# A change to a kernel

A Trainium2 kernel in raw Bass. Each change is traced through the code before it is run; then its result is given, and at the end why.

## The inputs

From the reference program:

~~~python
kernel_name = 'mk_adj_preln_d2_adj_512_130db9'
_drawn_inputs = setup_inputs
def setup_inputs(seed: int = 0):
    np.random.seed(seed)
    _w = jnp.asarray
    def _rec_inputs():
        import jax
        import jax.numpy as jnp
        _gk = jax.random.key(seed)
        x = 7.22e-05 + 1 * jax.random.normal(jax.random.fold_in(_gk, 1), (64, 256, 512), jnp.float32)
        _a = jax.random.bernoulli(jax.random.fold_in(_gk, 2), 0.125, (64, 256, 256))
        _a = jnp.logical_or(_a, jnp.swapaxes(_a, -1, -2))
        _a = jnp.logical_or(_a, jnp.eye(256, dtype=bool))
        _af = _a.astype(jnp.float32)
        _af = _af * jax.random.uniform(jax.random.fold_in(_gk, 3), (64, 256, 256), jnp.float32, 0.05, 1)
        adj = _af
        return x, adj
    x, adj = _rec_inputs()
    def _L0_gnn_setup():
        import jax, jax.numpy as jnp
        import numpy as np
        B, N, D = (8, 2048, 512)
        key = jax.random.key(seed)
        ks = jax.random.split(key, 8)
        scale = 0.5 / np.sqrt(D)
        x = jax.random.normal(ks[0], (B, N, D), dtype=jnp.float32)
        adj = jax.random.uniform(ks[1], (B, N, N), dtype=jnp.float32)
        Wq_w = jax.random.normal(ks[2], (D, D), dtype=jnp.float32) * scale
        Wk_w = jax.random.normal(ks[3], (D, D), dtype=jnp.float32) * scale
        Wv_w = jax.random.normal(ks[4], (D, D), dtype=jnp.float32) * scale
        Wq_b = jnp.zeros((D,), dtype=jnp.float32)
        Wk_b = jnp.zeros((D,), dtype=jnp.float32)
        Wv_b = jnp.zeros((D,), dtype=jnp.float32)
        return {'x': x, 'adj': adj, 'Wq_w': Wq_w, 'Wq_b': Wq_b, 'Wk_w': Wk_w, 'Wk_b': Wk_b, 'Wv_w': Wv_w, 'Wv_b': Wv_b}
    _L0_gnn_all = _L0_gnn_setup()
    _L0_gnn_in = {k: v for k, v in _L0_gnn_all.items() if k in ('Wq_w', 'Wq_b', 'Wk_w', 'Wk_b', 'Wv_w', 'Wv_b', )}
    del _L0_gnn_all
    def _L1_gnn_setup():
        import jax, jax.numpy as jnp
        import numpy as np
        EPS = 1e-06
        key = jax.random.key(seed)
        k1, k2, k3 = jax.random.split(key, 3)
        B, N, F, O = (8, 4096, 512, 512)
        x = jax.random.normal(k1, (B, N, F), dtype=jnp.float32)
        adj = jax.random.uniform(k2, (B, N, N), dtype=jnp.float32)
        W = jax.random.normal(k3, (O, 2 * F), dtype=jnp.float32) * (1.0 / np.sqrt(2 * F))
        return {'x': x, 'adj': adj, 'W': W}
    _L1_gnn_all = _L1_gnn_setup()
    _L1_gnn_in = {k: v for k, v in _L1_gnn_all.items() if k in ('W', )}
    del _L1_gnn_all
    return {
        "x": x,
        "adj": adj,
        "L0_gnn_Wq_w": _L0_gnn_in["Wq_w"],
        "L0_gnn_Wq_b": _L0_gnn_in["Wq_b"],
        "L0_gnn_Wk_w": _L0_gnn_in["Wk_w"],
        "L0_gnn_Wk_b": _L0_gnn_in["Wk_b"],
        "L0_gnn_Wv_w": _L0_gnn_in["Wv_w"],
        "L0_gnn_Wv_b": _L0_gnn_in["Wv_b"],
        "L1_gnn_W": _L1_gnn_in["W"],
    }
def setup_inputs(seed=0):
    import zlib
    import numpy as np
    out = dict(_drawn_inputs(seed))
    spreads = {'L0_gnn_Wq_b': (0.0, 0.1), 'L0_gnn_Wk_b': (0.0, 0.1), 'L0_gnn_Wv_b': (0.0, 0.1)}
    factors = {}
    for name, (base, spread) in spreads.items():
        noise = np.random.default_rng([zlib.crc32(name.encode()), seed]).standard_normal(out[name].shape)
        drawn = base * np.exp(spread * noise) if base else spread * noise
        out[name] = jnp.asarray(drawn.astype(out[name].dtype))
    for name, factor in factors.items():
        out[name] = (out[name] * factor).astype(out[name].dtype)
    return out
~~~

## The kernel

This version passes the check below. Parts that the changes do not touch are left out, as marked.

~~~python
from contextlib import ExitStack
import concourse.bass as bass
from concourse import mybir
F32 = mybir.dt.float32
F32R = mybir.dt.float32r
I32 = mybir.dt.int32
ALU = mybir.AluOpType
ACT = mybir.ActivationFunctionType
AX_X = mybir.AxisListType.X
P = 128
LN_EPS = 1e-5
DEG_EPS = 1e-6
Q = 32
A11, A12, S1, S3, S2, A22, S4 = range(1, 8)
T3, T1, T2, T4, B22, B21, B11 = range(1, 8)
PRODUCTS = (A11, A12, S1, S2, S3, A22, S4)
WEIGHTS = (B11, B21, T1, T2, T3, T4, B22)
ROUNDS = 2
PER_PAIR = len(PRODUCTS) * ROUNDS
X_BANK, Y_BANK, Z_BANK = (4, 2), (5, 6), (7, 3)
KP_BANK, V_BANK, SCORE_BANK = (5, 6, 2, 7), (3, 7, 0, 1), (0, 1)
AZ_BANK, AV_BANK, SUM_BANK = (1, 0, 4, 2), (3, 1, 0, 4), 7
LAST_AZ_BANK, LAST_AV_BANK, LAST_SUM_BANK = (1, 0, 7, 3), (5, 3, 7, 1), 6
TR_BANK, U_BANK, BIAS_BANK = (4, 5, 6, 7), 4, 0
def products_done(p, r):
    return ROUNDS * p + r + 1
def gnn_layers(nc, x, x_t, adj, adj_t, wq, bq, wk, bk, wv_t, bv, w1_t, out):
    graphs, nodes, dim = x.shape
    G = 2
    PAIRS = graphs // G
    NT = nodes // P
    T = G * NT
    DT = dim // P
    N = T * P
# ... lines 35 to 39 left out
    turned_d = nc.dram_tensor("turned_store", (2, G, P // Q, Q, P // Q, DT * NT * Q), F32, kind="Internal").ap()
    n_d = nc.dram_tensor("n_store", (2, P, DT, dim), F32, kind="Internal").ap()
    t_d = nc.dram_tensor("t_store", (2, P, DT, dim), F32, kind="Internal").ap()
    with ExitStack() as ctx:
        def sb(name, shape, dt=F32):
            return ctx.enter_context(nc.sbuf_tensor(name, shape, dt))
        def sem(name):
            return ctx.enter_context(nc.semaphore(name))
# ... lines 48 to 51 left out
        mix_h[T1], mix_l[T1] = n_h[:, 0:2, :], n_l[:, 0:2, :]
        mix_h[T2], mix_l[T2] = n_h[:, 2:4, :], n_l[:, 2:4, :]
        hT_h, hT_l = sb("hT_h", [P, DT, N], F32R), sb("hT_l", [P, DT, N], F32R)
        with nc.sbuf_tensor("g_full", [P, 2, 2, N], F32) as g_full:
            wz_raw = (g_full[:, 0], g_full[:, 1])
            u2 = (g_full[:, 0, 1, :], g_full[:, 1, 1, :])
        g_h, g_l = sb("g_h", [P, 2, N], F32R), sb("g_l", [P, 2, N], F32R)
        part_h = {A11: g_h[:, 0, :], A12: g_h[:, 1, :], S4: g_h[:, 0, :],
                  S1: hT_h[:, 0, :], S2: hT_h[:, 1, :], S3: hT_h[:, 2, :], A22: hT_h[:, 3, :]}
        part_l = {A11: g_l[:, 0, :], A12: g_l[:, 1, :], S4: g_l[:, 0, :],
                  S1: hT_l[:, 0, :], S2: hT_l[:, 1, :], S3: hT_l[:, 2, :], A22: hT_l[:, 3, :]}
        kz_h, kz_l = sb("kz_h", [P, 4, 512], F32R), sb("kz_l", [P, 4, 512], F32R)
        v_h, v_l = sb("v_h", [P, T, dim], F32R), sb("v_l", [P, T, dim], F32R)
        w_h, w_l = sb("w_h", [P, G, NT, nodes], F32R), sb("w_l", [P, G, NT, nodes], F32R)
        at_h, at_l = sb("at_h", [P, T, nodes], F32R), sb("at_l", [P, T, nodes], F32R)
        x_in = sb("x_in", [P, T, dim])
        xb = sb("xb", [P, T, dim])
        x1 = sb("x1", [P, T, dim])
        h = sb("h", [P, T, dim])
        y = sb("y", [P, dim])
        adjT = sb("adjT", [P, T, nodes])
        p0 = sb("p0", [P, ROUNDS, dim])
        p0_copy = (p0[:, 0], p0[:, 1])
        w = sb("w", [P, G, NT, nodes])
        ha1 = tuple(w[:, r, :, :].rearrange("p t n -> p (t n)") for r in range(ROUNDS))
        adj_in = w[:, :, :, :].rearrange("p g t n -> p (g t) n")
        wb_parts = w[:, :, :, :].rearrange("p g t n -> p g (t n)")
        blocks = sb("blocks", [P, Q // 8, DT, NT, Q])
        turned = sb("turned", [P, G, P // Q, DT, NT, Q])
        adj_last = blocks[:, :, :, :, :].rearrange("p j c t b -> p (j c t b)").rearrange("p (t n) -> p t n", n=nodes)
        turned_w = turned[:, :, :, :, :, :].rearrange("p g i c t b -> p (g i c t b)").rearrange("p (t o) -> p t o", o=dim)
        wh_raw = (x1[:, 0:2, :], x1[:, 2:4, :])
        mix_raw = {B11: wz_raw[0], B21: wz_raw[1], B22: wh_raw[1], T3: wb_parts, T1: wh_raw[0], T2: wh_raw[1], T4: wz_raw[1]}
        at_w = tuple(a[:, :, :].rearrange("p t n -> p (t n)").rearrange("p (k o) -> p k o", o=dim) for a in (at_h, at_l))
        kz_w = (kz_h[:, 0:2, :], kz_l[:, 0:2, :])
        ident = sb("ident", [P, P])
        diagonal = sb("diagonal", [P, P], I32)
        BLOCKS = N // Q
        block_sums = ident[:, 0:BLOCKS]
        beside = ident[0:Q, BLOCKS:5 * BLOCKS].rearrange("c (k n) -> c k n", n=BLOCKS)
        inverses = ident[0:Q, 5 * BLOCKS:7 * BLOCKS].rearrange("c (k n) -> c k n", n=BLOCKS)
        ones = sb("ones", [P, 2], F32R)
        minus_half = sb("minus_half", [P, NT])
        bv_b = sb("bv_b", [P, dim])
        u_b = sb("u_b", [P, dim])
        bq_c, bk_c = sb("bq_c", [P, DT]), sb("bk_c", [P, DT])
        kp_bias = sb("kp_bias", [P, DT])
        bqk = sb("bqk", [P, 1])
        key_bias = sb("key_bias", [P, T])
        stats = [sb(f"stats{n}", [P, T, 6]) for n in range(2)]
        mean_var = [sb(f"mean_var{n}", [P, T, 2]) for n in range(2)]
        var_eps = [sb(f"var_eps{n}", [P, T]) for n in range(2)]
        mean_sum = [sb(f"mean_sum{n}", [P, T]) for n in range(2)]
        rs = [sb(f"rs{n}", [P, 2, T]) for n in range(2)]
        half_rstd = [sb(f"half_rstd{n}", [P, T]) for n in range(2)]
        deg, deg_inv = sb("deg", [P, T]), sb("deg_inv", [P, T])
        sums, sum_inv = sb("sums", [P, T]), sb("sum_inv", [P, T])
        bank = [ctx.enter_context(nc.psum_tensor(f"bank{b}", [P, 512], F32)) for b in range(8)]
        wqk_loaded = [sem(f"wqk_loaded{o}") for o in range(DT)]
        bias_loaded, bv_loaded = sem("bias_loaded"), sem("bv_loaded")
        wv_loaded, wz_loaded, wh_loaded = sem("wv_loaded"), sem("wz_loaded"), sem("wh_loaded")
        consts, ident_zero, ident_done = sem("consts"), sem("ident_zero"), sem("ident_done")
        diagonal_done = sem("diagonal_done")
        parts_done, setup_psum = sem("parts_done"), sem("setup_psum")
        n_high, n_split = sem("n_high"), sem("n_split")
        n_stored, n_loaded = sem("n_stored"), [sem(f"n{k}_loaded") for k in range(2)]
        t_stored, t_loaded = sem("t_stored"), [sem(f"t{k + 1}_loaded") for k in range(2)]
        u_done, bias_columns_done = sem("u_done"), sem("bias_columns_done")
        wv_high, wv_split = sem("wv_high"), sem("wv_split")
        mixed, mix_high, mix_split = sem("mixed"), sem("mix_high"), sem("mix_split")
        b_high, b_split, t2_split = sem("b_high"), sem("b_split"), sem("t2_split")
        x_loaded, adj_loaded, adjT_loaded = sem("x_loaded"), sem("adj_loaded"), sem("adjT_loaded")
        h_turned, g_turned = sem("h_turned"), sem("g_turned")
        h_stored, g_stored = [sem(f"h_stored{g}") for g in range(G)], [sem(f"g_stored{g}") for g in range(G)]
        h_moved, g_moved = [sem(f"h_moved{g}") for g in range(G)], [sem(f"g_moved{g}") for g in range(G)]
        out_stored = [sem(f"out_stored{t}") for t in range(T)]
        stats_done = [sem(f"stats_done{n}") for n in range(2)]
        aggr_done = [sem(f"aggr_done{n}") for n in range(2)]
        moments_done = [sem(f"moments_done{n}") for n in range(2)]
        rstd_done = [sem(f"rstd_done{n}") for n in range(2)]
        shift_done = [sem(f"shift_done{n}") for n in range(2)]
        h_done = [sem(f"h_done{n}") for n in range(2)]
        key_bias_done, xb_done = sem("key_bias_done"), sem("xb_done")
        deg_done = sem("deg_done")
        first_psum, first_high, first_split = sem("first_psum"), sem("first_high"), sem("first_split")
        hT_high, hT_split = sem("hT_high"), sem("hT_split")
        combined, part_high, part_split = sem("combined"), sem("part_high"), sem("part_split")
        at_high, at_split = sem("at_high"), sem("at_split")
        kp_half, kp_psum, kp_high, kp_split = sem("kp_half"), sem("kp_psum"), sem("kp_high"), sem("kp_split")
        v_psum, v_high, v_split = sem("v_psum"), sem("v_high"), sem("v_split")
        p_psum, z_summed = sem("p_psum"), sem("z_summed")
        p0_copied, u2_copied, u3_copied = sem("p0_copied"), sem("u2_copied"), sem("u3_copied")
        ha1_done, ha0_done = sem("ha1_done"), sem("ha0_done")
        z_high, z_split = sem("z_high"), sem("z_split")
        score_psum, exp_done = sem("score_psum"), sem("exp_done")
        w_done, w_high, w_split, w_summed = sem("w_done"), sem("w_high"), sem("w_split"), sem("w_summed")
        sum_taken = sem("sum_taken")
        w_turned, blocks_summed, sums_beside = sem("w_turned"), sem("blocks_summed"), sem("sums_beside")
        sums_inverted, sums_spread = sem("sums_inverted"), sem("sums_spread")
        sum_psum, sum_inv_done = sem("sum_psum"), sem("sum_inv_done")
        av_psum, x1_done = sem("av_psum"), sem("x1_done")
        az_psum, y_done, x2_done = sem("az_psum"), sem("y_done"), sem("x2_done")
        rectified, last_x2 = sem("rectified"), sem("last_x2")
        def steps(engine, first_step, step, last_step, final_step):
            first_step()
            step(1)
            with engine.Fori(2, PAIRS - 1) as i:
                step(i)
            last_step(PAIRS - 1)
            final_step(PAIRS)
        def is_first(i):
            return isinstance(i, int) and i == 1
        def turned_tile(t):
            return turned[:, t // NT, :, :, t % NT, :].rearrange("p i c b -> p c i b")
        def by_blocks(transposed, t):
            return transposed[:, :, t * P:(t + 1) * P].rearrange("p c (i b) -> p c i b", b=Q)
        def quarter(g, k):
            return turned[:, g, :, 2 * k:2 * k + 2, :, :].rearrange("p i c t b -> p i (c t) b")
        def is_last(j):
            return isinstance(j, int) and j == PAIRS - 1
        def staged(j):
            place = xb[:, 0, :] if is_last(j) else y[:, :]
            return place.rearrange("p (i k b) -> p i k b", i=P // Q, b=Q)
        def part_source(j, m):
            return {A11: quarter(0, 0), A12: quarter(0, 1), A22: quarter(1, 1), S3: quarter(1, 0)}.get(m, staged(j))
        def part_blocks(part):
            return part.rearrange("p (k i b) -> p i k b", i=P // Q, b=Q)
        def split_w(engine, i, g):
            engine.wait_ge(w_high, G * i + g + 1)
            engine.tensor_tensor(w_l[:, g], w[:, g], w_h[:, g].bitcast(F32), ALU.subtract).then_inc(w_split, 1)
        def fold_w(engine, i, g):
            engine.wait_ge(w_split, G * i + g + 1)
            engine.tensor_tensor(w[:, g, 0, :], w[:, g, 0, :], w[:, g, 1, :], ALU.add).then_inc(w_summed, 1)
        block = ctx.enter_context(nc.Block())
        @block.sync
        def _(sp):
            def load_x(i):
                sp.dma_start(x_in[:, :, :], x_d[i]).then_inc(x_loaded, 16)
            def load_adjT(i):
                sp.dma_start(adjT[:, :, :], adjT_d[i]).then_inc(adjT_loaded, 16)
            def store_blocks(k, g, blocks_done, count, stored):
                sp.wait_ge(blocks_done, count)
                sp.dma_start(turned_d[k, g].rearrange("i a j n -> (i a) (j n)"),
                             blocks[:, :, :, :, :].rearrange("p j c t b -> p (j c t b)")).then_inc(stored[g], 16)
            def load_turned(k, g, moved):
                for jj in range(P // Q):
                    sp.dma_start(turned[jj * Q:(jj + 1) * Q, g].rearrange("a i c t b -> a i (c t b)"),
                                 turned_d[k, g, :, :, jj].rearrange("i a n -> a i n")).then_inc(moved[g], 16)
            def move_g(j):
                for g in range(G):
                    store_blocks(1, g, g_turned, T * j + NT * (g + 1), g_stored)
                    sp.wait_ge(g_stored[g], 16 * (j + 1))
                    load_turned(1, g, g_moved)
            def store_t(k):
                sp.wait_ge(*((mix_split, T1) if k == 0 else (t2_split, 1)))
                hi, lo = (at_w, kz_w)[k]
                sp.dma_start(t_d[0, :, 2 * k:2 * k + 2, :], hi.bitcast(F32)).then_inc(t_stored, 16)
                sp.dma_start(t_d[1, :, 2 * k:2 * k + 2, :], lo.bitcast(F32)).then_inc(t_stored, 16)
            def load_t(k):
                half = slice(2 * k, 2 * k + 2)
                sp.dma_start(n_h[:, half, :].bitcast(F32), t_d[0, :, half, :]).then_inc(t_loaded[k], 16)
                sp.dma_start(n_l[:, half, :].bitcast(F32), t_d[1, :, half, :]).then_inc(t_loaded[k], 16)
            def load_n(j, p):
                half = slice(2 * (p - 2), 2 * (p - 1))
                sp.wait_ge(p_psum, PER_PAIR * j + products_done(p, 1))
                sp.dma_start(n_h[:, half, :].bitcast(F32), n_d[0, :, half, :]).then_inc(n_loaded[p - 2], 16)
                sp.dma_start(n_l[:, half, :].bitcast(F32), n_d[1, :, half, :]).then_inc(n_loaded[p - 2], 16)
            def load_adj(i):
                sp.wait_ge(w_turned, i)
                sp.dma_start(adj_in, adj_d[i]).then_inc(adj_loaded, 16)
            def store_out(j, src):
                for t in range(T):
                    sp.wait_ge(x2_done, T * j + t + 1)
                    sp.dma_start(out_d[j, t], src[:, t, :]).then_inc(out_stored[t], 16)
            for o in range(DT):
                rows = slice(o * P, (o + 1) * P)
                sp.dma_start(x1[:, o, :], wq[rows]).then_inc(wqk_loaded[o], 16)
                sp.dma_start(xb[:, o, :], wk[rows]).then_inc(wqk_loaded[o], 16)
                if o == 0:
                    load_x(0)
                if o == 1:
                    sp.dma_start(bq_c[:, :], bq.rearrange("(t p) -> p t", p=P),
                                 allow_slow_non_contiguous=True).then_inc(bias_loaded, 16)
                    sp.dma_start(bk_c[:, :], bk.rearrange("(t p) -> p t", p=P),
                                 allow_slow_non_contiguous=True).then_inc(bias_loaded, 16)
            sp.dma_start(bv_b[:, :], bv.rearrange("(a d) -> a d", a=1).to_broadcast([P, dim])).then_inc(bv_loaded, 16)
            sp.dma_start(turned_w, wv_t.rearrange("(t p) o -> p t o", p=P)).then_inc(wv_loaded, 16)
            for k in range(2):
                sp.dma_start(wz_raw[k], w1_t[dim:2 * dim].rearrange("(t p) o -> p t o", p=P)[:, 2 * k:2 * k + 2, :]
                             ).then_inc(wz_loaded, 16)
            load_adjT(0)
            sp.wait_ge(setup_psum, DT)
            sp.wait_ge(parts_done, 2 * DT + 1)
            sp.dma_start(x1[:, :, :], w1_t[0:dim].rearrange("(t p) o -> p t o", p=P)).then_inc(wh_loaded, 16)
            sp.wait_ge(xb_done, T)
            load_x(1)
            def first_step():
                store_blocks(0, 0, h_turned, NT, h_stored)
                sp.wait_ge(h_stored[0], 16)
                load_turned(0, 0, h_moved)
                store_blocks(0, 1, h_turned, T, h_stored)
                store_t(0)
                sp.wait_ge(h_stored[1], 16)
                load_turned(0, 1, h_moved)
                store_t(1)
                sp.wait_ge(w_split, G)
                sp.dma_start(adj_in, adj_d[0]).then_inc(adj_loaded, 16)
                sp.wait_ge(n_split, DT)
                sp.dma_start(n_d[0], n_h[:, :, :].bitcast(F32)).then_inc(n_stored, 16)
                sp.dma_start(n_d[1], n_l[:, :, :].bitcast(F32)).then_inc(n_stored, 16)
                sp.wait_ge(at_split, 1)
                load_adjT(1)
            def step(i):
                j = i - 1
                if is_first(i):
                    sp.wait_ge(n_stored, 32)
                    sp.wait_ge(t_stored, 64)
                sp.wait_ge(kp_half, i + 1)
                load_t(0)
                sp.wait_ge(xb_done, T * (i + 1))
                load_x(i + 1)
                move_g(j)
                sp.wait_ge(kp_psum, DT * (i + 1))
                load_t(1)
                store_blocks(0, 0, h_turned, T * i + NT, h_stored)
                load_n(j, 2)
                load_n(j, 3)
                store_blocks(0, 1, h_turned, T * (i + 1), h_stored)
                load_turned(0, 0, h_moved)
                sp.wait_ge(h_stored[1], 16 * (i + 1))
                load_turned(0, 1, h_moved)
                store_out(j, x1)
                load_adj(i)
                sp.wait_ge(at_split, i + 1)
                load_adjT(i + 1)
            def last_step(i):
                j = i - 1
                sp.wait_ge(kp_half, i + 1)
                load_t(0)
                move_g(j)
                sp.wait_ge(kp_psum, DT * (i + 1))
                load_t(1)
                move_g(i)
                sp.dma_start(adj_last, adj_d[i]).then_inc(adj_loaded, 16)
                store_out(j, x1)
            def final_step(i):
                j = i - 1
                for t in range(T):
                    sp.wait_ge(*((last_x2, t + 1) if t < NT else (x2_done, T * j + t - NT + 1)))
                    sp.dma_start(out_d[j, t], x_in[:, t, :]).then_inc(out_stored[t], 16)
            steps(sp, first_step, step, last_step, final_step)
            for t in range(T):
                sp.wait_ge(out_stored[t], 16 * PAIRS)
        @block.gpsimd
        def _(pool):
            pool.memset(minus_half[:, :], -0.5).then_inc(consts, 1)
            pool.memset(y[:, :], 1.0).then_inc(consts, 1)
            pool.memset(ident[:, :], 0.0).then_inc(ident_zero, 1)
            pool.wait_ge(ident_zero, 1)
            pool.affine_select(out=ident[:, :], in_=ident[:, :], compare_op=ALU.not_equal, fill=1.0,
                               base=0, pattern=[[-1, P]], channel_multiplier=1).then_inc(ident_done, 1)
            pool.wait_ge(ident_done, 1)
            pool.tensor_scalar(diagonal[:, :], ident[:, :], -1.0, None, ALU.mult).then_inc(diagonal_done, 1)
            def scale_and_shift(n, i, g):
                tiles = slice(NT * g, NT * g + NT)
                pool.wait_ge(moments_done[n], 2 * (G * i + g + 1))
                pool.tensor_tensor(rs[n][:, 0, tiles], var_eps[n][:, tiles], minus_half[:, :],
                                   ALU.pow).then_inc(rstd_done[n], 1)
                pool.wait_ge(rstd_done[n], 2 * (G * i + g) + 1)
                pool.tensor_tensor(half_rstd[n][:, tiles], rs[n][:, 0, tiles], minus_half[:, :],
                                   ALU.mult).then_inc(rstd_done[n], 1)
                pool.wait_ge(rstd_done[n], 2 * (G * i + g) + 2)
                pool.tensor_tensor(rs[n][:, 1, tiles], mean_sum[n][:, tiles], half_rstd[n][:, tiles],
                                   ALU.mult).then_inc(shift_done[n], 1)
            def add_bv(i, t):
                if t == 0:
                    pool.wait_ge(x_loaded, 16 * (i + 1))
                pool.tensor_tensor(xb[:, t, :], x_in[:, t, :], bv_b[:, :], ALU.add).then_inc(xb_done, 1)
            def low_hT(i, t):
                pool.wait_ge(hT_high, T * (i - 1) + t + 1)
                pool.tensor_tensor(by_blocks(hT_l, t), turned_tile(t), by_blocks(hT_h, t).bitcast(F32),
                                   ALU.subtract).then_inc(hT_split, 1)
            def low_part(j, m):
                pool.wait_ge(part_high, 7 * j + m)
                pool.tensor_tensor(part_blocks(part_l[m]), part_source(j, m), part_blocks(part_h[m]).bitcast(F32),
                                   ALU.subtract).then_inc(part_split, 1)
            def low_mix(m):
                hi, lo = at_w if m == T1 else (mix_h[m][:, :, :], mix_l[m][:, :, :])
                pool.wait_ge(mix_high, m)
                pool.tensor_tensor(lo, mix_raw[m], hi.bitcast(F32), ALU.subtract).then_inc(mix_split, 1)
            def mix(dst, a, b):
                pool.tensor_tensor(dst, a, b, ALU.subtract).then_inc(mixed, 1)
            def low_at(i):
                pool.wait_ge(at_high, i + 1)
                pool.tensor_tensor(at_l[:, :, :], adjT[:, :, :], at_h[:, :, :].bitcast(F32),
                                   ALU.subtract).then_inc(at_split, 1)
            def begin(i):
                for t in range(T):
                    pool.wait_ge(x1_done, T * (i - 1) + t + 1)
                    add_bv(i, t)
                    if t in (1, 2):
                        scale_and_shift(1, i - 1, t - 1)
# ... lines 354 to 427 left out
        def _(pe):
# ... lines 429 to 435 left out
            def turn_first(dt):
                for t in range(T):
                    mm = pe.transpose(bank[TR_BANK[dt]][:, t * P:(t + 1) * P], h[:, t, dt * P:(dt + 1) * P], ident[:, :])
                mm.then_inc(first_psum, 1)
# ... lines 440 to 511 left out
            def v(i, t):
                if t >= 2:
                    pe.wait_ge(w_done, G * i + t - 1)
                rows = slice(t * P, (t + 1) * P)
                product(bank[V_BANK[t]][:, :], [(hT_h[:, c, rows], hT_l[:, c, rows], wv_h[:, c, :], wv_l[:, c, :])
                                                for c in range(DT)]).then_inc(v_psum, 1)
# ... lines 518 to 541 left out
            def az(j, t, dst):
                g, it = divmod(t, NT)
                rows = slice(it * P, (it + 1) * P)
                product(bank[dst][:, :],
                        [(at_h[:, c, rows], at_l[:, c, rows], kz_h[:, c, :], kz_l[:, c, :])
                         for c in range(NT * g, NT * (g + 1))]).then_inc(az_psum, 1)
# ... lines 548 to 562 left out
            def layer0(i):
                j = i - 1
                all_kp(i)
                pe.wait_ge(x1_done, T * j + 1)
                v(i, 0)
                pe.wait_ge(x1_done, T * (j + 1))
                for g in range(G):
                    scores(i, g)
                for t in range(1, T):
                    v(i, t)
            def step(i):
# ... lines 574 to 584 left out
                pe.wait_ge(part_split, 7 * j + S1)
                pe.wait_ge(t_loaded[0], 32 * (j + 1))
                pe.wait_ge(v_split, T * i + 2)
                strassen(j, 2, 0)
                strassen(j, 2, 1)
                pe.wait_ge(part_split, 7 * j + S2)
                pe.wait_ge(t_loaded[1], 32 * (j + 1))
                pe.wait_ge(p0_copied, ROUNDS * j + 1)
                strassen(j, 3, 0)
# ... lines 594 to 626 left out
            def last_step(i):
# ... lines 628 to 641 left out
                pe.wait_ge(part_split, 7 * j + S1)
                pe.wait_ge(t_loaded[0], 32 * (j + 1))
                pe.wait_ge(x1_done, T * i + 3)
                strassen(j, 2, 0)
                strassen(j, 2, 1)
                pe.wait_ge(part_split, 7 * j + S2)
                pe.wait_ge(t_loaded[1], 32 * (j + 1))
                pe.wait_ge(p0_copied, ROUNDS * j + 1)
                strassen(j, 3, 0)
# ... lines 651 to 717 left out
        def _(act):
            def high(dst, src, full, count, done):
                act.wait_ge(full, count)
                nc.scalar.activation(dst, src, ACT.Copy).then_inc(done, 1)
            def relu_norm(n, src, i, t):
                if t % NT == 0:
                    act.wait_ge(shift_done[n], G * i + t // NT + 1)
                nc.scalar.activation(h[:, t, :], src[:, t, :], ACT.Relu, bias=rs[n][:, 1, t:t + 1],
                                     scale=rs[n][:, 0, t:t + 1]).then_inc(h_done[n], 1)
            def high_hT(i, t):
                if t % NT == 0:
                    act.wait_ge(h_moved[t // NT], 64 * i)
                nc.scalar.activation(by_blocks(hT_h, t), turned_tile(t), ACT.Copy).then_inc(hT_high, 1)
            def high_mix(m):
                dst = {T1: at_w[0], T2: kz_w[0]}.get(m, mix_h[m][:, :, :])
                nc.scalar.activation(dst, mix_raw[m], ACT.Copy).then_inc(mix_high, 1)
            for t in range(T):
                relu_norm(0, x_in, 0, t)
# ... lines 736 to 741 left out
            def high_kp(i, dt):
                act.wait_ge(kp_psum, DT * i + dt + 1)
                nc.scalar.activation(kz_h[:, dt, :], bank[KP_BANK[dt]][:, :], ACT.Identity,
                                     bias=kp_bias[:, dt:dt + 1]).then_inc(kp_high, 1)
            def exp(i, g):
                act.wait_ge(score_psum, G * i + g + 1)
                for kt in range(NT):
                    keys = bank[SCORE_BANK[g]][:, kt * nodes:(kt + 1) * nodes]
                    nc.scalar.activation(keys, keys, ACT.Exp, bias=key_bias[:, NT * g + kt:NT * g + kt + 1]).then_inc(exp_done, 1)
            def high_v(i, t):
                high(v_h[:, t, :], bank[V_BANK[t]][:, :], v_psum, T * i + t + 1, v_high)
            def high_w(i, g):
                act.wait_ge(w_done, G * i + g + 1)
                nc.scalar.activation(w_h[:, g], w[:, g], ACT.Copy).then_inc(w_high, 1)
            def sums_side_by_side(i):
                act.wait_ge(blocks_summed, i)
                for k in range(P // Q):
                    nc.scalar.activation(beside[:, k, :], block_sums[k * Q:(k + 1) * Q, :], ACT.Copy).then_inc(sums_beside, 1)
            def spread_inverses(i):
                act.wait_ge(sums_inverted, 2 * i)
                for m in range(P // Q):
                    nc.scalar.activation(sum_inv[m * Q:(m + 1) * Q, :],
                                         inverses[:, 1, :].rearrange("c (t m) -> c m t", m=P // Q)[:, m, :],
                                         ACT.Copy).then_inc(sums_spread, 1)
            def high_part(j, m):
                nc.scalar.activation(part_blocks(part_h[m]), part_source(j, m), ACT.Copy).then_inc(part_high, 1)
            def copy_p0(j, r):
                act.wait_ge(p_psum, PER_PAIR * j + products_done(0, r))
                nc.scalar.activation(p0_copy[r], bank[X_BANK[r]][:, :], ACT.Copy).then_inc(p0_copied, 1)
            def copy_u3(j, r):
                act.wait_ge(p_psum, PER_PAIR * j + products_done(4, r))
                nc.scalar.activation(ha1[r], bank[X_BANK[r]][:, :], ACT.Copy).then_inc(u3_copied, 1)
            def copy_u2(j, r):
                act.wait_ge(p_psum, PER_PAIR * j + products_done(3, r))
                nc.scalar.activation(u2[r], bank[X_BANK[r]][:, :], ACT.Copy).then_inc(u2_copied, 1)
            def high_z(j, t):
                g, r = divmod(t, NT)
                if g == 0:
                    high(kz_h[:, t, :], bank[Y_BANK[r]][:, :], z_summed, ROUNDS * j + r + 1, z_high)
                else:
                    high(kz_h[:, t, :], bank[X_BANK[r]][:, :], p_psum, PER_PAIR * j + products_done(5, r), z_high)
            def high_at(i):
                nc.scalar.activation(at_h[:, :, :], adjT[:, :, :], ACT.Copy).then_inc(at_high, 1)
            def first_step():
                act.wait_ge(bias_columns_done, 2)
                high_kp(0, 0)
                high(mix_h[B22][:, :, :], mix_raw[B22], wh_loaded, 16, b_high)
                high_kp(0, 1)
                for m in (B21, B11):
                    nc.scalar.activation(mix_h[m][:, :, :], mix_raw[m], ACT.Copy).then_inc(b_high, 1)
                act.wait_ge(mixed, 1)
                high_mix(T3)
                high_kp(0, 2)
                high_kp(0, 3)
                act.wait_ge(key_bias_done, T)
                for t in range(T):
                    relu_norm(0, x_in, 1, t)
                act.wait_ge(mix_split, T3)
                for g in range(G):
                    exp(0, g)
                high_v(0, 0)
                for g in range(G):
                    high_w(0, g)
                act.wait_ge(mixed, 2)
                high_mix(T1)
                high_v(0, 1)
                act.wait_ge(mixed, 3)
                high_mix(T2)
                high_v(0, 2)
                high_hT(1, 0)
                high_hT(1, 1)
                high_v(0, 3)
                high_hT(1, 2)
                high_hT(1, 3)
                act.wait_ge(mixed, 4)
                high_mix(T4)
                act.wait_ge(adjT_loaded, 16)
                act.wait_ge(t_stored, 32)
                high_at(0)
            def layer0(i):
                j = i - 1
                src = x1
                act.wait_ge(key_bias_done, T * (i + 1))
                relu_norm(1, src, j, 0)
                relu_norm(1, src, j, 1)
                if is_first(i):
                    act.wait_ge(t_stored, 64)
                high_kp(i, 0)
                high_kp(i, 1)
                relu_norm(1, src, j, 2)
                relu_norm(1, src, j, 3)
                high_kp(i, 2)
                high_kp(i, 3)
                high_v(i, 0)
                exp(i, 0)
                exp(i, 1)
                high_w(i, 0)
                if is_first(i):
                    act.wait_ge(mix_split, 3)
                    act.wait_ge(b_split, 3)
                else:
                    act.wait_ge(p_psum, PER_PAIR * j)
                    act.wait_ge(y_done, T * j - NT)
                act.wait_ge(g_moved[0], 64 * (j + 1))
                high_part(j, A11)
                high_part(j, A12)
                high_w(i, 1)
            def step(i):
                j = i - 1
                layer0(i)
                act.wait_ge(g_turned, T * (j + 1))
                relu_norm(0, x_in, i + 1, 0)
                relu_norm(0, x_in, i + 1, 1)
                high_v(i, 1)
                high_v(i, 2)
                act.wait_ge(v_psum, T * (i + 1))
                act.wait_ge(combined, 4 * j + 1)
                high_part(j, S1)
                act.wait_ge(combined, 4 * j + 2)
                high_part(j, S3)
                relu_norm(0, x_in, i + 1, 2)
                relu_norm(0, x_in, i + 1, 3)
                high_v(i, 3)
                copy_p0(j, 0)
                copy_p0(j, 1)
                act.wait_ge(combined, 4 * j + 3)
                high_part(j, S2)
                high_part(j, A22)
                high_z(j, 0)
                high_z(j, 1)
                act.wait_ge(combined, 4 * j + 4)
                act.wait_ge(p_psum, PER_PAIR * j + products_done(0, 1))
                high_part(j, S4)
                copy_u2(j, 0)
                copy_u2(j, 1)
                act.wait_ge(w_turned, i)
                copy_u3(j, 0)
                copy_u3(j, 1)
                sums_side_by_side(i)
                high_z(j, 2)
                high_z(j, 3)
                spread_inverses(i)
                act.wait_ge(p_psum, PER_PAIR * j + products_done(5, 1))
                for t in range(T):
                    high_hT(i + 1, t)
                act.wait_ge(adjT_loaded, 16 * (i + 1))
                act.wait_ge(az_psum, T * (j + 1))
# ... lines 889 to 954 left out
        def _(dve):
            def low(dst, src, high_part, high_done, count, done):
                dve.wait_ge(high_done, count)
                nc.vector.tensor_tensor(dst, src, high_part.bitcast(F32), ALU.subtract).then_inc(done, 1)
            def turn(t, done):
                nc.vector.transpose(blocks[:, :, :, t % NT, :].rearrange("p j c b -> p c j b"),
                                    h[:, t, :].rearrange("p (c j b) -> p c j b", c=DT, b=Q)).then_inc(done, 1)
            def turn_h(i, g):
                dve.wait_ge(h_done[0], T * i + NT * (g + 1))
                if g:
                    dve.wait_ge(h_stored[0], 16 * i)
                for t in range(NT * g, NT * (g + 1)):
                    turn(t, h_turned)
            def turn_g(j, g):
                dve.wait_ge(h_done[1], T * j + NT * (g + 1))
                if g:
                    dve.wait_ge(g_stored[0], 16 * (j + 1))
                for t in range(NT * g, NT * (g + 1)):
                    turn(t, g_turned)
            def tile_stats(n, src, t):
                nc.vector.bn_stats(stats[n][:, t, :], src[:, t, :]).then_inc(stats_done[n], 1)
            def moments(n, i, g):
                tiles = slice(NT * g, NT * g + NT)
                dve.wait_ge(stats_done[n], T * i + NT * (g + 1))
                nc.vector.tensor_tensor(mean_sum[n][:, tiles], stats[n][:, tiles, 1], stats[n][:, tiles, 4],
                                        ALU.add).then_inc(moments_done[n], 1)
                for t in range(NT * g, NT * g + NT):
                    nc.vector.bn_aggr(mean_var[n][:, t, :], stats[n][:, t, :]).then_inc(aggr_done[n], 1)
                dve.wait_ge(aggr_done[n], T * i + NT * (g + 1))
                nc.vector.tensor_scalar(var_eps[n][:, tiles], mean_var[n][:, tiles, 1], LN_EPS, None,
                                        ALU.add).then_inc(moments_done[n], 1)
            def layer0_stats(i, g):
                dve.wait_ge(x_loaded, 16 * (i + 1))
                for t in range(NT * g, NT * (g + 1)):
                    tile_stats(0, x_in, t)
                moments(0, i, g)
            def degrees(i):
                dve.wait_ge(adj_loaded, 16 * (i + 1))
                nc.vector.tensor_reduce(deg[:, :], adj_last if is_last(i) else adj_in, AX_X, ALU.add).then_inc(deg_done, 1)
                dve.wait_ge(deg_done, 3 * i + 1)
                nc.vector.tensor_scalar(deg[:, :], deg[:, :], DEG_EPS, None, ALU.max).then_inc(deg_done, 1)
                dve.wait_ge(deg_done, 3 * i + 2)
                nc.vector.reciprocal(deg_inv[:, :], deg[:, :]).then_inc(deg_done, 1)
            def key_bias_of(i, t, ahead=True):
                if t % NT == 0:
                    dve.wait_ge(h_done[0], T * i + t + NT)
                if ahead and t == 0:
                    dve.wait_ge(exp_done, T * i)
                nc.vector.tensor_tensor_reduce(h[:, t, :], h[:, t, :], u_b[:, :], 1.0, bqk[:, 0:1],
                                               ALU.mult, ALU.add, key_bias[:, t:t + 1]).then_inc(key_bias_done, 1)
# ... lines 1005 to 1020 left out
            for dt in range(DT):
                low(hT_l[:, dt, :], bank[TR_BANK[dt]][:, :], hT_h[:, dt, :], first_high, dt + 1, first_split)
            for t in range(DT):
                low(n_l[:, t, :], bank[t][:, :], n_h[:, t, :], n_high, t + 1, n_split)
            dve.wait_ge(setup_psum, DT + 1)
            dve.wait_ge(diagonal_done, 1)
# ... lines 1027 to 1029 left out
            nc.vector.tensor_copy(bqk[:, :], bank[BIAS_BANK][:, DT:DT + 1]).then_inc(bias_columns_done, 1)
            low(wv_l[:, :, :], turned_w, wv_h[:, :, :], wv_high, 1, wv_split)
            dve.wait_ge(bias_columns_done, 2)
            dve.wait_ge(u_done, 1)
            def low_kp(i, dt):
                dve.wait_ge(kp_high, DT * i + dt + 1)
                nc.vector.scalar_tensor_tensor(out=kz_l[:, dt, :], in0=bank[KP_BANK[dt]][:, :],
                                               scalar=kp_bias[:, dt:dt + 1], in1=kz_h[:, dt, :].bitcast(F32),
                                               op0=ALU.add, op1=ALU.subtract).then_inc(kp_split, 1)
            def low_hT(i, t):
                dve.wait_ge(hT_high, T * (i - 1) + t + 1)
                nc.vector.tensor_tensor(by_blocks(hT_l, t), turned_tile(t), by_blocks(hT_h, t).bitcast(F32),
                                        ALU.subtract).then_inc(hT_split, 1)
            def weigh(i, g):
                if g == 0:
                    dve.wait_ge(adjT_loaded, 16 * (i + 1))
                dve.wait_ge(exp_done, T * i + NT * (g + 1))
                nc.vector.tensor_tensor(w[:, g], bank[SCORE_BANK[g]][:, :].rearrange("p (t n) -> p t n", n=nodes),
                                        adjT[:, NT * g:NT * (g + 1), :], ALU.mult).then_inc(w_done, 1)
            def low_v(i, t):
                low(v_l[:, t, :], bank[V_BANK[t]][:, :], v_h[:, t, :], v_high, T * i + t + 1, v_split)
            def combine(dst, a, b, op):
                nc.vector.tensor_tensor(dst, a, b, op).then_inc(combined, 1)
            def combine_s1(j):
                dve.wait_ge(g_moved[1], 64 * (j + 1))
                combine(staged(j), quarter(1, 0), quarter(1, 1), ALU.add)
            def combine_s3(j):
                dve.wait_ge(combined, 4 * j + 1)
                combine(quarter(1, 0), quarter(0, 0), quarter(1, 0), ALU.subtract)
            def combine_s2(j):
                dve.wait_ge(part_split, 7 * j + S1)
                combine(staged(j), staged(j), quarter(0, 0), ALU.subtract)
            def combine_s4(j):
                dve.wait_ge(part_split, 7 * j + S2)
                combine(staged(j), quarter(0, 1), staged(j), ALU.subtract)
            def sum_z(j, r):
                dve.wait_ge(p_psum, PER_PAIR * j + products_done(1, r))
                dve.wait_ge(p0_copied, ROUNDS * j + r + 1)
                nc.vector.tensor_tensor(bank[Y_BANK[r]][:, :], bank[Y_BANK[r]][:, :], p0_copy[r], ALU.add).then_inc(z_summed, 1)
            def low_z(j, t):
                g, r = divmod(t, NT)
                low(kz_l[:, t, :], bank[(Y_BANK if g == 0 else X_BANK)[r]][:, :], kz_h[:, t, :], z_high, T * j + t + 1, z_split)
            def sum_ha1(j, r):
                dve.wait_ge(u3_copied, ROUNDS * j + r + 1)
                nc.vector.tensor_tensor(ha1[r], bank[Z_BANK[r]][:, :], ha1[r], ALU.add).then_inc(ha1_done, 1)
            def sum_ha0(j, r):
                dve.wait_ge(p_psum, PER_PAIR * j + products_done(6, r))
                dve.wait_ge(u2_copied, ROUNDS * j + r + 1)
                nc.vector.tensor_tensor(u2[r], bank[Z_BANK[r]][:, :], u2[r], ALU.add).then_inc(ha0_done, 1)
# ... lines 1079 to 1085 left out
            def layer1_x(j, t, az_bank, place):
                dve.wait_ge(y_done, T * j + t + 1)
                nc.vector.scalar_tensor_tensor(out=place[:, t, :], in0=bank[az_bank][:, :], scalar=0.0, in1=place[:, t, :],
                                               op0=ALU.max, op1=ALU.add).then_inc(x2_done, 1)
# ... lines 1090 to 1096 left out
            def layer0_result(i, t, av_bank, dst, free=None):
                dve.wait_ge(xb_done, T * i + t + 1)
                dve.wait_ge(av_psum, T * i + t + 1)
                if free is not None:
                    dve.wait_ge(out_stored[t], free)
                nc.vector.scalar_tensor_tensor(out=dst[:, t, :], in0=bank[av_bank][:, :],
                                               scalar=sum_inv[:, t:t + 1], in1=xb[:, t, :],
                                               op0=ALU.mult, op1=ALU.add).then_inc(x1_done, 1)
            def layer1_stats(i, t, src):
                dve.wait_ge(x1_done, T * i + t + 1)
                tile_stats(1, src, t)
            def turn_w(i):
                dve.wait_ge(key_bias_done, T * (i + 1) + 1)
                dve.wait_ge(w_summed, G * i)
                own = h[:, 0, :]
                nc.vector.transpose(own.rearrange("p (g j b) -> p g j b", g=G, b=Q),
                                    w[:, :, 0, :].rearrange("p g (j b) -> p g j b", b=Q)).then_inc(w_turned, 1)
                dve.wait_ge(w_turned, i)
                nc.vector.tensor_reduce(block_sums, own.rearrange("p (n b) -> p n b", b=Q), AX_X,
                                        ALU.add).then_inc(blocks_summed, 1)
            def invert_sums(i):
                dve.wait_ge(sums_beside, P // Q * i)
                nc.vector.tensor_reduce(inverses[:, 0, :], beside.rearrange("c k n -> c n k"), AX_X,
                                        ALU.add).then_inc(sums_inverted, 1)
                dve.wait_ge(sums_inverted, 2 * i - 1)
                nc.vector.reciprocal(inverses[:, 1, :], inverses[:, 0, :]).then_inc(sums_inverted, 1)
            def sum_inverses(n, sum_bank, place):
                dve.wait_ge(sum_psum, n + 1)
                own = place.rearrange("p (t n) -> p t n", t=T)
                every = bank[sum_bank][:, :].rearrange("p (t n) -> p t n", t=T)
                mask = diagonal[:, :].rearrange("p (a n) -> p a n", a=1).to_broadcast([P, T, P])
                nc.vector.tensor_tensor(own.bitcast(I32), every.bitcast(I32), mask,
                                        ALU.bitwise_and).then_inc(sum_taken, 1)
                dve.wait_ge(sum_taken, 2 * n + 1)
                nc.vector.tensor_reduce(sums[:, :], own, AX_X, ALU.add).then_inc(sum_taken, 1)
                dve.wait_ge(sum_taken, 2 * n + 2)
                nc.vector.reciprocal(sum_inv[:, :], sums[:, :]).then_inc(sum_inv_done, 1)
                dve.wait_ge(sum_inv_done, n + 1)
            def finish_layer0(i, av_banks, dst, free):
                layer0_result(i, 0, av_banks[0], dst, free)
                layer1_stats(i, 0, dst)
                layer0_result(i, 1, av_banks[1], dst, free)
                layer0_result(i, 2, av_banks[2], dst, free)
                layer1_stats(i, 1, dst)
                moments(1, i, 0)
                layer0_result(i, 3, av_banks[3], dst, free)
                layer1_stats(i, 2, dst)
                layer1_stats(i, 3, dst)
                moments(1, i, 1)
            def low_b(m):
                low(mix_l[m][:, :, :], mix_raw[m], mix_h[m][:, :, :], b_high, m - T4, b_split)
            def first_step():
                for t in range(T):
                    key_bias_of(0, t, ahead=False)
                    low_kp(0, t)
                layer0_stats(1, 0)
                layer0_stats(1, 1)
                turn_h(1, 0)
                low_b(B22)
                weigh(0, 0)
                turn_h(1, 1)
                weigh(0, 1)
                low_v(0, 0)
                low_b(B21)
                low_v(0, 1)
                key_bias_of(1, 0)
                low_v(0, 2)
                key_bias_of(1, 1)
                low(kz_w[1], mix_raw[T2], kz_w[0], mix_high, T2, t2_split)
                low_v(0, 3)
                sum_inverses(0, SUM_BANK, y[:, :])
                dve.wait_ge(mixed, 3)
                dve.wait_ge(mix_split, T1)
                layer0_result(0, 0, AV_BANK[0], x1)
                layer1_stats(0, 0, x1)
                layer0_result(0, 1, AV_BANK[1], x1)
                low_hT(1, 2)
                low_hT(1, 3)
                dve.wait_ge(mixed, 4)
                dve.wait_ge(t2_split, 1)
                layer0_result(0, 2, AV_BANK[2], x1)
                layer1_stats(0, 1, x1)
                moments(1, 0, 0)
                layer0_result(0, 3, AV_BANK[3], x1)
                layer1_stats(0, 2, x1)
                layer1_stats(0, 3, x1)
                moments(1, 0, 1)
                key_bias_of(1, 2)
                key_bias_of(1, 3)
            def layer0(i):
                j = i - 1
                degrees(j)
                dve.wait_ge(h_stored[1], 16 * i)
                dve.wait_ge(hT_split, T * i)
                turn_g(j, 0)
                for dt in range(DT):
                    low_kp(i, dt)
                if is_first(i):
                    low_b(B11)
                turn_g(j, 1)
                low_v(i, 0)
                weigh(i, 0)
            def step(i):
                j = i - 1
                layer0(i)
                layer0_stats(i + 1, 0)
                weigh(i, 1)
                layer0_stats(i + 1, 1)
                low_v(i, 1)
                if not is_first(i):
                    dve.wait_ge(x2_done, T * j)
                combine_s1(j)
                combine_s3(j)
                low_v(i, 2)
                dve.wait_ge(g_stored[1], 16 * (j + 1))
                turn_h(i + 1, 0)
                low_v(i, 3)
                combine_s2(j)
                sum_z(j, 0)
                sum_z(j, 1)
                low_z(j, 0)
                low_z(j, 1)
                combine_s4(j)
                dve.wait_ge(part_split, 7 * j + A22)
                turn_h(i + 1, 1)
                key_bias_of(i + 1, 0)
                turn_w(i)
                sum_ha1(j, 0)
                sum_ha1(j, 1)
                key_bias_of(i + 1, 1)
                key_bias_of(i + 1, 2)
                invert_sums(i)
                low_z(j, 2)
                key_bias_of(i + 1, 3)
                low_z(j, 3)
                dve.wait_ge(deg_done, 3 * (j + 1))
                sum_ha0(j, 0)
                layer1_result(j, 0, AZ_BANK[0], x1)
                sum_ha0(j, 1)
                layer1_result(j, 1, AZ_BANK[1], x1)
                layer1_result(j, 2, AZ_BANK[2], x1)
                layer1_result(j, 3, AZ_BANK[3], x1)
                dve.wait_ge(sums_spread, P // Q * i)
                finish_layer0(i, AV_BANK, x1, 16 * (j + 1))
            def last_step(i):
                j = i - 1
                layer0(i)
                weigh(i, 1)
                low_v(i, 1)
# ... lines 1246 to 1301 left out
_OUT = (64, 256, 512)
def kernel(**inputs):
# ... lines 1304 to 1315 left out
    args = [nc.dram_tensor(name, a.shape, F32, kind="ExternalInput").ap() for name, a in arrays.items()]
    out = nc.dram_tensor("out", _OUT, F32, kind="ExternalOutput").ap()
# ... lines 1318 to 1321 left out
~~~

## The check

Each version is built for the chip and then run in the instruction-level simulator with its race detector on. The run must end, and the outputs must be finite and agree with the reference within bounds. A version can fail by a data race, a semaphore race, a deadlock, NaN or inf, wrong values, a read of memory that it has not written, or a refusal by the build. The simulator fills memory that was never written with NaN and refuses most reads of bytes that still belong to an earlier tile.

## Change 1, to the kernel above

~~~diff
--- before.py
+++ after.py
@@ -115,7 +115,7 @@
         parts_done, setup_psum = sem("parts_done"), sem("setup_psum")
         n_high, n_split = sem("n_high"), sem("n_split")
         n_stored, n_loaded = sem("n_stored"), [sem(f"n{k}_loaded") for k in range(2)]
-        t_stored, t_loaded = sem("t_stored"), [sem(f"t{k + 1}_loaded") for k in range(2)]
+        t_stored, t_loaded = [sem(f"t{k + 1}_stored") for k in range(2)], [sem(f"t{k + 1}_loaded") for k in range(2)]
         u_done, bias_columns_done = sem("u_done"), sem("bias_columns_done")
         wv_high, wv_split = sem("wv_high"), sem("wv_split")
         mixed, mix_high, mix_split = sem("mixed"), sem("mix_high"), sem("mix_split")
@@ -205,8 +205,8 @@
             def store_t(k):
                 sp.wait_ge(*((mix_split, T1) if k == 0 else (t2_split, 1)))
                 hi, lo = (at_w, kz_w)[k]
-                sp.dma_start(t_d[0, :, 2 * k:2 * k + 2, :], hi.bitcast(F32)).then_inc(t_stored, 16)
-                sp.dma_start(t_d[1, :, 2 * k:2 * k + 2, :], lo.bitcast(F32)).then_inc(t_stored, 16)
+                sp.dma_start(t_d[0, :, 2 * k:2 * k + 2, :], hi.bitcast(F32)).then_inc(t_stored[k], 16)
+                sp.dma_start(t_d[1, :, 2 * k:2 * k + 2, :], lo.bitcast(F32)).then_inc(t_stored[k], 16)
             def load_t(k):
                 half = slice(2 * k, 2 * k + 2)
                 sp.dma_start(n_h[:, half, :].bitcast(F32), t_d[0, :, half, :]).then_inc(t_loaded[k], 16)
@@ -250,9 +250,9 @@
                 sp.wait_ge(h_stored[0], 16)
                 load_turned(0, 0, h_moved)
                 store_blocks(0, 1, h_turned, T, h_stored)
-                store_t(0)
                 sp.wait_ge(h_stored[1], 16)
                 load_turned(0, 1, h_moved)
+                store_t(0)
                 store_t(1)
                 sp.wait_ge(w_split, G)
                 sp.dma_start(adj_in, adj_d[0]).then_inc(adj_loaded, 16)
@@ -265,7 +265,8 @@
                 j = i - 1
                 if is_first(i):
                     sp.wait_ge(n_stored, 32)
-                    sp.wait_ge(t_stored, 64)
+                    for stored in t_stored:
+                        sp.wait_ge(stored, 32)
                 sp.wait_ge(kp_half, i + 1)
                 load_t(0)
                 sp.wait_ge(xb_done, T * (i + 1))
@@ -816,7 +817,7 @@
                 act.wait_ge(mixed, 4)
                 high_mix(T4)
                 act.wait_ge(adjT_loaded, 16)
-                act.wait_ge(t_stored, 32)
+                act.wait_ge(t_stored[0], 32)
                 high_at(0)
             def layer0(i):
                 j = i - 1
@@ -825,7 +826,7 @@
                 relu_norm(1, src, j, 0)
                 relu_norm(1, src, j, 1)
                 if is_first(i):
-                    act.wait_ge(t_stored, 64)
+                    act.wait_ge(t_stored[1], 32)
                 high_kp(i, 0)
                 high_kp(i, 1)
                 relu_norm(1, src, j, 2)
@@ -1161,10 +1162,9 @@
                 low_v(0, 1)
                 key_bias_of(1, 0)
                 low_v(0, 2)
-                key_bias_of(1, 1)
-                low(kz_w[1], mix_raw[T2], kz_w[0], mix_high, T2, t2_split)
                 low_v(0, 3)
                 sum_inverses(0, SUM_BANK, y[:, :])
+                low(kz_w[1], mix_raw[T2], kz_w[0], mix_high, T2, t2_split)
                 dve.wait_ge(mixed, 3)
                 dve.wait_ge(mix_split, T1)
                 layer0_result(0, 0, AV_BANK[0], x1)
@@ -1181,8 +1181,8 @@
                 layer1_stats(0, 2, x1)
                 layer1_stats(0, 3, x1)
                 moments(1, 0, 1)
-                key_bias_of(1, 2)
-                key_bias_of(1, 3)
+                for t in range(1, T):
+                    key_bias_of(1, t)
             def layer0(i):
                 j = i - 1
                 degrees(j)
~~~

### Trace

1. The diff, hunk by hunk.
 - a: `t_stored` becomes two semaphores, `t1_stored` and `t2_stored`.
 - b: `store_t(k)` increments `t_stored[k]` by 16 in each of its two DMAs, which read `at_w` or `kz_w` and write `t_d`.
 - c: SP `first_step` moves `store_t(0)` behind the wait on `h_stored[1]` and behind `load_turned(0, 1)`.
 - d: SP `step(1)` waits for 32 on each of the two semaphores.
 - e: ACT waits `t_stored[0]` >= 32 before `high_at(0)`.
 - f: ACT waits `t_stored[1]` >= 32 before `high_kp(1, 0)`.
 - g: DVE `first_step` moves the low half of T2 (`kz_l[:, 0:2]`, from `x1[:, 2:4]`) behind `low_v(0, 3)` and `sum_inverses`, and removes `key_bias_of(1, 1)` from there.
 - h: `key_bias_of(1, 1..3)` now run together at the end of DVE `first_step`.

2. Hunks a and b, counts. `store_t` runs for k = 0 and k = 1 only, with two DMAs each, so each semaphore ends at 32. The old single one ended at 64. Every rewritten wait asks for 32, the final full value, so partial increments of 16 engines cannot satisfy it early. The Trainium skill says that two DMAs sharing a semaphore can fill an intermediate count; with all DMAs of that semaphore required, no such mixture exists. One more semaphore is needed. The printed declarations come to about 112 before the change, against the 256 on the core, of which some are reserved.

3. Hunk e: who overwrites what store 0 reads? `at_w` is `at_h` and `at_l`. `high_at(0)` writes `at_h` after `t_stored[0]` reaches 32, so both the hi and lo DMAs have landed. Pool's `low_at(0)` writes `at_l` after `at_high` >= 1, which follows that ACT instruction. Both old sources are protected.

4. Hunk f: who overwrites `kz_h[:, 0:2]` and `kz_l[:, 0:2]`? `high_kp(1, 0)` is the next writer of `kz_h`, behind `t_stored[1]` >= 32. `low_kp(1, dt)` writes `kz_l` only after `kp_high` >= 4 + dt + 1, hence after that same wait. Dropping the wait on store 0 at this place loses nothing: ACT already waited on it before `high_at(0)`, in program order.

5. Hunk d: `load_t(0)` reads `t_d[.., 0:2]` and `load_t(1)` reads the other half. Both come after SP has waited 32 and 32, and `n_stored` 32 still protects the DRAM copy of N before `n_h` is overwritten. Later trips need no repeat, since `t_d` is not written again by any printed line.

6. Hunk c: did the `mix_split` wait in `store_t(0)` protect `load_turned(0, 1)`? That load writes `turned[:, 1]`, which aliases `turned_w`. DVE reads `turned_w` in `low(wv_l, ...)` before its `first_step`. `store_blocks(0, 1, ...)` waits `h_turned` >= 4, given by `turn_h(1, 1)` later on DVE's in-order queue, and the ACT read of `turned_w` stands behind `wv_high`. T3, T1, T2 and T4 raw data live in `w`, `x1` and `g_full`, none in `turned`. The removed precedence protected no byte of this load. The wait `mix_split` >= 2 still comes before the read of `at_w`.

7. Is another SP access shifted in front of its guard? The `adj_in` load, which overwrites `w`, still follows both `store_t` calls and `w_split` >= 2. The T3 raw data in `w` was consumed before `exp(0, g)`, since ACT waits `mix_split` >= T3 first. The order remains.

8. Hunk g, data. The moved T2 low reads `x1[:, 2:4]` and `kz_h[:, 0:2]` after `mix_high` >= 3. ACT's `high_mix(T2)` follows both `exp(0, g)`, which waited `score_psum` 1 and 2, so PE had finished reading the kp operands in `kz_h` and `kz_l`. Next question: who destroys `x1[:, 2:4]` meanwhile? `layer0_result(0, 2)` does, and it still waits `t2_split` >= 1 and `mixed` >= 4. `layer0_result(0, 0)` and `(0, 1)` write only tiles 0 and 1, behind `mixed` 3 and `mix_split` 2. `sum_inverses` uses `y`, bank 7, `sums` and `sum_inv`, disjoint from the moved operands.

9. Hunk g, progress. `t2_split` now depends on `sum_psum` >= 1. SP blocks at `store_t(1)` until then. What SP issues afterwards is `adj_in`, the N stores and `load_adjT(1)`. Does PE's first sum need one of them? Sum and attention products of pair 0 use `w_h`/`w_l` and `v_h`/`v_l`. Their splits need `adjT` of pair 0, loaded before, and `low_v(0, 3)`, which now comes earlier. ACT's `high_v(0, 3)` stands behind `high_hT(1, 0)` and needs `h_moved[0]`, which SP issues before `store_t(1)`. `high_hT(1, 2)` needs `h_moved[1]`, now also issued before either store. ACT stops for stores only at `high_at(0)`, on store 0, whose gate is Pool's T1 low and not DVE. No printed chain returns to `t2_split`. PE `first_step` and `sum_direct` are left out, so a wait of theirs on `t2_split` cannot be excluded by reading, nor one in the unprinted Pool first step.

10. Hunk h, data. `key_bias_of(1, 1)` reads and rewrites `h[:, 1]` and writes `key_bias[:, 1]`. `key_bias_of(1, 0)` stays in place and has waited `h_done[0]` >= 6 and `exp_done` >= 4, so the source is written and `exp(0, g)` has read the old bias. `turn_h(1, 0)` read `h[:, 1]` earlier on DVE. The next ACT writer, `relu_norm(1, x1, 0, 0)`, waits `key_bias_done` >= 8. The increments are 4 in pair 0, one in place, then three at the end: 8 exactly. Tile 2 still waits `h_done[0]` >= 8.

11. Does the later `key_bias_done` close a cycle? Before the last three, DVE waits, among others, for `x1_done`, statistics and aggregation of its own, `hT_high` from ACT's first step, `av_psum` from PE, and `xb_done` and `mixed` from Pool. ACT in `layer0(1)` produces none of those for pair 0. Pool's `scale_and_shift(1, 0, g)` needs `moments_done[1]`, given by DVE before the key biases. `turn_w(1)` asks `key_bias_done` >= 9, met by `key_bias_of(2, 0)` just before it. The counts agree.

12. Weighing. All changed accesses have ordering lines, and the semaphore split makes the store waits exact. The riskiest change is the T2 low behind `sum_inverses`; its data is closed by `dve.wait_ge(t2_split, 1)` before `layer0_result(0, 2)` and by `act.wait_ge(t_stored[1], 32)` before the new kp. The remaining doubt is a hang through an unprinted wait of PE or Pool. The forecast is a pass.

Verdict before the run: it passes the check (chance of passing: 90 in 100).

### Result

The version passed the check.

## Why change 1 passed

A near version failed with a semaphore race:

~~~text
SemaphoreRace: Activation (I-2152) waits for semaphore $120 t_stored >= 32, which can be met by SP (I-88) (incremented it to 16), SP (I-89) (incremented it to 32) and also by SP (I-91) (incremented it to 48), SP (I-92) (incremented it to 64): on hardware the wait may pass after either.
~~~

From that version to this one:

~~~diff
--- before.py
+++ after.py
@@ -116,5 +116,5 @@
         n_high, n_split = sem("n_high"), sem("n_split")
         n_stored, n_loaded = sem("n_stored"), [sem(f"n{k}_loaded") for k in range(2)]
-        t_stored, t_loaded = sem("t_stored"), [sem(f"t{k + 1}_loaded") for k in range(2)]
+        t_stored, t_loaded = [sem(f"t{k + 1}_stored") for k in range(2)], [sem(f"t{k + 1}_loaded") for k in range(2)]
         u_done, bias_columns_done = sem("u_done"), sem("bias_columns_done")
         wv_high, wv_split = sem("wv_high"), sem("wv_split")
@@ -206,6 +206,6 @@
                 sp.wait_ge(*((mix_split, T1) if k == 0 else (t2_split, 1)))
                 hi, lo = (at_w, kz_w)[k]
-                sp.dma_start(t_d[0, :, 2 * k:2 * k + 2, :], hi.bitcast(F32)).then_inc(t_stored, 16)
-                sp.dma_start(t_d[1, :, 2 * k:2 * k + 2, :], lo.bitcast(F32)).then_inc(t_stored, 16)
+                sp.dma_start(t_d[0, :, 2 * k:2 * k + 2, :], hi.bitcast(F32)).then_inc(t_stored[k], 16)
+                sp.dma_start(t_d[1, :, 2 * k:2 * k + 2, :], lo.bitcast(F32)).then_inc(t_stored[k], 16)
             def load_t(k):
                 half = slice(2 * k, 2 * k + 2)
@@ -266,5 +266,6 @@
                 if is_first(i):
                     sp.wait_ge(n_stored, 32)
-                    sp.wait_ge(t_stored, 64)
+                    for stored in t_stored:
+                        sp.wait_ge(stored, 32)
                 sp.wait_ge(kp_half, i + 1)
                 load_t(0)
@@ -817,5 +818,5 @@
                 high_mix(T4)
                 act.wait_ge(adjT_loaded, 16)
-                act.wait_ge(t_stored, 32)
+                act.wait_ge(t_stored[0], 32)
                 high_at(0)
             def layer0(i):
@@ -826,5 +827,5 @@
                 relu_norm(1, src, j, 1)
                 if is_first(i):
-                    act.wait_ge(t_stored, 64)
+                    act.wait_ge(t_stored[1], 32)
                 high_kp(i, 0)
                 high_kp(i, 1)
~~~

The easiest place to break was `high_at(0)`, which overwrites `at_h`, the high source of `store_t(0)`. ACT must know that both DMAs of that store have landed. The near version counted all four T stores on one `t_stored`. Its `act.wait_ge(t_stored, 32)` could be met by I-88 and I-89, likely the T1 stores, or by increments of I-91 and I-92, likely the T2 stores. SP issues them with only a wait on `t2_split` between, and nothing makes SP wait for the first pair to complete before it issues the second.

The message gives the rule: a wait that different increments can meet may pass after either. The Trainium skill's DMA page agrees: two DMAs in flight on one semaphore can fill an intermediate count.

Here `.then_inc(t_stored[k], 16)` gives each half its own semaphore, and `act.wait_ge(t_stored[0], 32)` asks for that semaphore's full total. `act.wait_ge(t_stored[1], 32)` guards `kz_h` before `high_kp(1, 0)`, and SP waits for 32 on both before `load_t(0)`.

The passing kernel had the same 32 of 64 on one semaphore, with the `h_stored[1]` wait and `load_turned(0, 1)` between the stores. A chip was not run.

The trace in hindsight. The forecast was right. Steps 2 and 3 decided it: each semaphore's full 32 is required, so ACT's write of `at_h` follows the T1 stores. Step 2 did not single out the old `t_stored` >= 32 of 64 as the hazard.

Step 9 is false in "ACT stops for stores only at `high_at(0)`": ACT also waits `t_stored[1]` >= 32 before `high_kp(1, 0)`, as step 4 says. It is also false in "whose gate is Pool's T1 low and not DVE": SP reaches `store_t(0)` only after `h_turned` >= 4, from DVE's `turn_h`, and `h_stored[1]` >= 16.

Step 9 left PE's and Pool's unprinted waits open; the pass settles that no hang arose in the simulator.

To carry over. When DMA stores that share a semaphore are moved closer together, check every wait for less than the total: if later stores can add to the count before earlier ones land, the wait does not name its store, while one semaphore per store group with a wait for its full total does.
